# Three-bank PSUM rotation shared by per-head score halves and the small transposes, sums and logits, with reworked waits

A Trainium2 kernel in raw Bass, reviewed for correctness before it was run.

## The reference

~~~python
import numpy as np
import jax
import jax.numpy as jnp
def _softmax(x, axis=-1):
    return jax.nn.softmax(x, axis=axis)
def _gelu(x):
    return jax.nn.gelu(x, approximate=True)
def _silu(x):
    return jax.nn.silu(x)
def _sigmoid(x):
    return jax.nn.sigmoid(x)
def _layernorm(x, axis=-1, eps=1e-05):
    m = jnp.mean(x, axis=axis, keepdims=True)
    v = jnp.var(x, axis=axis, keepdims=True)
    return (x - m) / jnp.sqrt(v + eps)
def _scatter_add(tgt, idx, src, axis=0):
    return tgt.at[idx].add(src)
def _segment_sum(src, seg, n):
    return jax.ops.segment_sum(src, seg, n)
kernel_name = 'mk_sandwich_d1_jaxref_r8_5de0bf'
def setup_inputs(seed: int=0):
    np.random.seed(seed)
    _w = jnp.asarray
    def _L0_attn_setup():
        import jax, jax.numpy as jnp
        import numpy as np
        H = 16
        D = 64
        E = 128
        NEG_INF = float('-inf')
        def _layer_norm(x, g, b, eps=1e-05):
            mu = jnp.mean(x, axis=-1, keepdims=True)
            var = jnp.mean(jnp.square(x - mu), axis=-1, keepdims=True)
            return (x - mu) * jax.lax.rsqrt(var + eps) * g + b
        key = jax.random.key(seed)
        ks = jax.random.split(key, 10)
        B, S = (2, 256)
        sc_in = 1.0 / np.sqrt(E)
        sc_h = 1.0 / np.sqrt(H * D)
        return {'x': jax.random.normal(ks[0], (B, S, E), jnp.float32), 'ln_g': jnp.ones((E,), jnp.float32), 'ln_b': jnp.zeros((E,), jnp.float32), 'wq': jax.random.uniform(ks[1], (E, H * D), jnp.float32, -sc_in, sc_in), 'bq': jnp.zeros((H * D,), jnp.float32), 'wk': jax.random.uniform(ks[2], (E, H * D), jnp.float32, -sc_in, sc_in), 'bk': jnp.zeros((H * D,), jnp.float32), 'wv': jax.random.uniform(ks[3], (E, H * D), jnp.float32, -sc_in, sc_in), 'bv': jnp.zeros((H * D,), jnp.float32), 'w0': jax.random.uniform(ks[4], (H * D, E), jnp.float32, -sc_h, sc_h), 'b0': jnp.zeros((E,), jnp.float32)}
    _L0_attn_in = _L0_attn_setup()
    def _L0_ffn_setup():
        import jax, jax.numpy as jnp
        import numpy as np
        B, L, H = (32, 64, 128)
        E, R, TOP_K = (8, 16, 2)
        def _gates(cls, router_w):
            logits = jnp.einsum('bh,eh->be', cls, router_w)
            top_vals, top_idx = jax.lax.top_k(logits, TOP_K)
            mask = jnp.full_like(logits, -jnp.inf)
            rows = jnp.arange(logits.shape[0])[:, None]
            mask = mask.at[rows, top_idx].set(top_vals)
            return jax.nn.softmax(mask, axis=1)
        key = jax.random.key(seed)
        k1, k2, k3, k4 = jax.random.split(key, 4)
        x = jax.random.normal(k1, (B, L, H), dtype=jnp.float32)
        router_w = jax.random.normal(k2, (E, H), dtype=jnp.float32) * 0.02
        lora_down = jax.random.normal(k3, (E, R, H), dtype=jnp.float32) * (1.0 / np.sqrt(H))
        lora_up = jax.random.normal(k4, (E, H, R), dtype=jnp.float32) * (1.0 / np.sqrt(R))
        return {'x': x, 'router_w': router_w, 'lora_down': lora_down, 'lora_up': lora_up}
    _L0_ffn_in = _L0_ffn_setup()
    _d = {'L0_attn_x': _L0_attn_in['x'], 'L0_attn_ln_g': _L0_attn_in['ln_g'], 'L0_attn_ln_b': _L0_attn_in['ln_b'], 'L0_attn_wq': _L0_attn_in['wq'], 'L0_attn_bq': _L0_attn_in['bq'], 'L0_attn_wk': _L0_attn_in['wk'], 'L0_attn_bk': _L0_attn_in['bk'], 'L0_attn_wv': _L0_attn_in['wv'], 'L0_attn_bv': _L0_attn_in['bv'], 'L0_attn_w0': _L0_attn_in['w0'], 'L0_attn_b0': _L0_attn_in['b0'], 'L0_ffn_router_w': _L0_ffn_in['router_w'], 'L0_ffn_lora_down': _L0_ffn_in['lora_down'], 'L0_ffn_lora_up': _L0_ffn_in['lora_up']}
    _x0 = _d['L0_attn_x']
    _d['L0_attn_x'] = jax.random.normal(jax.random.fold_in(jax.random.key(seed), 1), (4, 1024, 128), dtype=_x0.dtype)
    del _x0
    return _d
def reference(L0_attn_x, L0_attn_ln_g, L0_attn_ln_b, L0_attn_wq, L0_attn_bq, L0_attn_wk, L0_attn_bk, L0_attn_wv, L0_attn_bv, L0_attn_w0, L0_attn_b0, L0_ffn_router_w, L0_ffn_lora_down, L0_ffn_lora_up):
    def _L0_attn_ref(x, ln_g, ln_b, wq, bq, wk, bk, wv, bv, w0, b0):
        import jax, jax.numpy as jnp
        import numpy as np
        H = 16
        D = 64
        E = 128
        NEG_INF = float('-inf')
        def _layer_norm(x, g, b, eps=1e-05):
            mu = jnp.mean(x, axis=-1, keepdims=True)
            var = jnp.mean(jnp.square(x - mu), axis=-1, keepdims=True)
            return (x - mu) * jax.lax.rsqrt(var + eps) * g + b
        B, S, _ = x.shape
        residual = x
        xn = _layer_norm(x, ln_g, ln_b)
        q = (xn @ wq + bq).reshape(B, S, H, D).transpose(0, 2, 1, 3)
        k = (xn @ wk + bk).reshape(B, S, H, D).transpose(0, 2, 1, 3)
        v = (xn @ wv + bv).reshape(B, S, H, D).transpose(0, 2, 1, 3)
        scores = jnp.einsum('bhqd,bhkd->bhqk', q, k) / jnp.sqrt(jnp.float32(D))
        mask = jnp.tril(jnp.ones((S, S), bool), k=-1)
        scores = jnp.where(mask, NEG_INF, scores)
        a = jax.nn.softmax(scores, axis=-1)
        h = jnp.einsum('bhqk,bhkd->bhqd', a, v)
        h = h.transpose(0, 2, 1, 3).reshape(B, S, H * D)
        return h @ w0 + b0 + residual
    def _L0_ffn_ref(x, router_w, lora_down, lora_up):
        import jax, jax.numpy as jnp
        import numpy as np
        B, L, H = (32, 64, 128)
        E, R, TOP_K = (8, 16, 2)
        def _gates(cls, router_w):
            logits = jnp.einsum('bh,eh->be', cls, router_w)
            top_vals, top_idx = jax.lax.top_k(logits, TOP_K)
            mask = jnp.full_like(logits, -jnp.inf)
            rows = jnp.arange(logits.shape[0])[:, None]
            mask = mask.at[rows, top_idx].set(top_vals)
            return jax.nn.softmax(mask, axis=1)
        gates = _gates(x[:, 0, :], router_w)
        down = jnp.einsum('blh,erh->bler', x, lora_down)
        weighted = jnp.einsum('bler,ehr,be->blh', down, lora_up, gates)
        return x + weighted
    x = L0_attn_x
    x = x + _layernorm(_L0_attn_ref(_layernorm(x, axis=-1), L0_attn_ln_g, L0_attn_ln_b, L0_attn_wq, L0_attn_bq, L0_attn_wk, L0_attn_bk, L0_attn_wv, L0_attn_bv, L0_attn_w0, L0_attn_b0), axis=-1)
    x = x + _layernorm(_L0_ffn_ref(_layernorm(x, axis=-1), L0_ffn_router_w, L0_ffn_lora_down, L0_ffn_lora_up), axis=-1)
    return x
_drawn_inputs = setup_inputs
def setup_inputs(seed=0):
    import zlib
    import numpy as np
    out = dict(_drawn_inputs(seed))
    spreads = {'L0_attn_ln_g': (1.0, 0.6),
     'L0_attn_ln_b': (0.0, 0.325),
     'L0_attn_bq': (0.0, 0.8),
     'L0_attn_bk': (0.0, 2.0),
     'L0_attn_bv': (0.0, 0.28),
     'L0_attn_b0': (0.0, 0.1)}
    factors = {'L0_attn_wq': 7.414, 'L0_attn_wk': 7.365}
    for name, (base, spread) in spreads.items():
        noise = np.random.default_rng([zlib.crc32(name.encode()), seed]).standard_normal(out[name].shape)
        drawn = base * np.exp(spread * noise) if base else spread * noise
        out[name] = jnp.asarray(drawn.astype(out[name].dtype))
    for name, factor in factors.items():
        out[name] = (out[name] * factor).astype(out[name].dtype)
    return out
~~~

## The kernel before

This version passed the check below.

Parts that the change does not touch are left out, as marked.

~~~python
import concourse.bass as bass
from concourse import mybir
from contextlib import ExitStack
def sandwich_kernel(nc, x, ln_gb, w_pairs, qk_bias, bv, w0, b0, router_t, down_t, up_r, out, sums_dram):
    fp32, fp32r, bf16 = mybir.dt.float32, mybir.dt.float32r, mybir.dt.bfloat16
    ALU = mybir.AluOpType
    ACT = mybir.ActivationFunctionType
    AX = mybir.AxisListType
    P = 128
    T, E = x.shape
    B = 4
    S = T // B
    QB = S // P
    HD = w0.shape[0]
    D = 64
    PAIRS = HD // P
    N = B * PAIRS
    HALF = S // 2
    EXPERTS = router_t.shape[1]
    RANK = P // EXPERTS
    EPS = 1e-5
    SCALE = D ** -0.5
    MASKED = -1e30
    TILES = [[(0, 7, 512, 0)], [(0, 6, 512, 0)], [(0, 5, 512, 0)],
             [(0, 1, 256, 0)], [(0, 4, 512, 0)], [(0, 3, 512, 0)], [(0, 2, 384, 0), (0, 0, 128, 384)],
             [(1, 7, 512, 0)], [(1, 6, 384, 0), (1, 4, 128, 384)], [(1, 5, 256, 0)]]
    STEPS = len(TILES)
    T_STEPS = [range(0, 3), range(3, 7), range(7, 10)]
    BLOCKS = [[(0, 512, 512, 0, False)], [(0, 0, 512, 0, True)], [(1, 512, 512, 0, False)],
# ... lines 30 to 32 left out
    BLOCK_STEPS = len(BLOCKS)
    S_STEPS = [(1, range(3, 6)), (1, range(6, 9)), (2, range(0, 3))]
    ORDER = ["STSTTS", "STTSTTS", "STSTTS"]
    RING = 5
    FIRST = [0, 7]
    LAST = [6, 9]
    SUMMED = [s for s in range(STEPS) if s not in FIRST]
    LAST_SUMS = [(N - 1, 6), (N - 1, 8), (N - 1, 9)]
    def in_width(s):
        return sum(w for _, _, w, _ in TILES[s])
    def fills(t, g):
        found = []
        c, i = divmod(t, PAIRS) if t >= 0 else (0, -1)
        after, before = 1 <= c < B and t < N, 0 <= c < B - 1 and t >= 0
        x, y = ((1, 0), (1, 0), (0, 1))[g]
        if t == -2:
            x = (1, 0, 1)[g]
        if t + 2 < N:
            found.append(((("q", t + 2, 0), ("k", t + 2, 0), ("v", (t + 2) // 2, t % 2))[g], x))
        if g == 0:
            if 2 <= t < N:
                found.append((("out", t - 2, 0), y))
            if 1 <= t < N:
                found.append((("sum", t - 1, 0), "pp"))
            if t == 0:
                found.insert(0, (("c0", 0, 0), "pp"))
        if g == 2 and -1 <= t < N - 1:
            found.insert(0, (("m", t + 1, 0), "pp"))
        if after and (i, g) == (5, 1):
            found.append((("u", c - 1, 0), y))
        if after and (i, g) == (5, 2):
            found.append((("logit", c - 1, 0), "pp"))
        if before and (i, g) == (5, 2):
            found.append((("z", c + 1, 0), y))
        if after and (i, g) == (6, 1):
            found.append((("mix", c - 1, 0), y))
        if after and (i, g) == (6, 2):
            found.append((("up", c - 1, 0), y))
        return found
    USE = {}
    count = {"pp": 0, 0: 0, 1: 0}
    filled = {}
    for t in range(-2, N):
        for g in range(3):
            filled[t, g] = dict(count)
            for use, bank in fills(t, g):
                USE[use] = (bank, count[bank])
                count[bank] += 1
    filled[N, 0] = dict(count)
    ROOT_TIMES = [(1, 1, 0, 1), (2, 0, 2, 0), (3, 2, 1, 1), (4, 1, 3, 0), (7, 2, 4, 0)]
    ctx = ExitStack()
    with ctx:
        def sb(name, shape, dt=fp32):
            return ctx.enter_context(nc.sbuf_tensor(name, shape, dt))
        def ps(name, shape, dt=fp32):
            return ctx.enter_context(nc.psum_tensor(name, shape, dt))
        def sem(name):
            return ctx.enter_context(nc.semaphore(name))
        ident = sb("ident", [P, P])
        ident_bf = sb("ident_bf", [P, P], bf16)
        ident_half = sb("ident_half", [P, 2, P], bf16)
        mask_half = sb("mask_half", [P, 2, P], bf16)
        pick = sb("pick", [P, P], bf16)
# ... lines 96 to 130 left out
        gate = sb("gate", [P, 8, EXPERTS])
        rank8 = sb("rank8", [P, 2, EXPERTS, EXPERTS])
        first_tok = sb("first_tok", [P, P])
        x_a = sb("x_a", [P, QB, E])
        y_a = sb("y_a", [P, QB, E])
        z_a = x_a
        x_b = sb("x_b", [P, QB, E])
        res_b = sb("res_b", [P, QB, E])
        u_b = sb("u_b", [P, QB, E])
        u_t = sb("u_t", [P, S])
        stats = [sb(f"stats{i}", [P, QB, 6]) for i in range(5)]
        moments = [sb(f"moments{i}", [P, QB, 4]) for i in range(5)]
        s_ps = ps("s_ps", [P, 2, HALF])
        st = [ps(f"st{i}", [P, 2, HALF]) for i in range(2)]
        both = ps("both", [P, 2, HALF])
        po, pp = both[:, 0, :], both[:, 1, :]
        s_small, s_const, s_w_high, s_w_low = (sem(n) for n in ("s_small", "s_const", "s_w_high", "s_w_low"))
        s_w = [sem("s_w_first"), sem("s_w_rest")]
        s_x = [sem("s_x_first"), sem("s_x_second")]
        s_xa, s_xb, s_cols, s_zero = sem("s_xa"), sem("s_xb"), sem("s_cols"), sem("s_zero")
        s_link, s_pool_link, s_zt_out = sem("s_link"), sem("s_pool_link"), sem("s_zt_out")
        s_least = sem("s_least")
        s_var, s_root = sem("s_var"), sem("s_root")
        s_ya0 = sem("s_ya0")
        s_ya, s_y, s_z0, s_z, s_zt = sem("s_ya"), sem("s_y"), sem("s_z0"), sem("s_z"), sem("s_zt")
        s_xt, s_xhigh, s_xlow = sem("s_xt"), sem("s_xhigh"), sem("s_xlow")
        s_r, s_x1, s_u, s_ut_out, s_first = sem("s_r"), sem("s_x1"), sem("s_u"), sem("s_ut_out"), sem("s_first")
        s_lm, s_ge, s_gate, s_dg, s_upg, s_f = (sem(n) for n in ("s_lm", "s_ge", "s_gate", "s_dg", "s_upg", "s_f"))
        s_tail_free = sem("s_tail_free")
        s_n3, s_res, s_out = sem("s_n3"), sem("s_res"), sem("s_out")
        s_last_sum, s_last_o, s_last_out, s_last_r, s_last_u, s_last_turn, s_last_logit, s_last_down, s_last_up, s_last_f, s_last = (
            sem(n) for n in ("s_last_sum", "s_last_o", "s_last_out", "s_last_r", "s_last_u", "s_last_turn",
                             "s_last_logit", "s_last_down", "s_last_up", "s_last_f", "s_last"))
        s_bvw = sem("s_bvw")
        s_fill = {bank: sem(f"s_fill_{bank}") for bank in ("pp", 0, 1)}
        s_free = {bank: sem(f"s_free_{bank}") for bank in ("pp", 0, 1)}
        s_high = sem("s_high")
        s_score, s_max, s_shift, s_shift_row = (sem(n) for n in ("s_score", "s_max", "s_shift", "s_shift_row"))
        s_st, s_exp, s_pv, s_add = sem("s_st"), sem("s_exp"), sem("s_pv"), sem("s_add")
        s_o, s_sums, s_inv, s_inv_out, s_inv_row, s_norm = (
            sem(n) for n in ("s_o", "s_sums", "s_inv", "s_inv_out", "s_inv_row", "s_norm"))
        block = ctx.enter_context(nc.Block())
        SLOTS = range(-2, N)
        ROOTS = 4
        def reach(eng, semaphore, count):
            if count > 0:
                eng.wait_ge(semaphore, count)
        def at(*use):
            bank, _ = USE[use]
            return pp[:] if bank == "pp" else st[bank][:].rearrange("p h q -> p (h q)")
        def wait_filled(eng, *use):
            bank, index = USE[use]
            eng.wait_ge(s_fill[bank], index + 1)
        def wait_taken(eng, *use):
            bank, index = USE[use]
            eng.wait_ge(s_free[bank], index + 1)
        def root_count(norm, c):
            order = ROOTS
            for b in range(B):
                for _, _, n, ahead in ROOT_TIMES:
                    of = b + 1 if ahead else b - 1
                    if 0 <= of < B and (n > 1 or of > 0):
                        order += 1
                        if (n, of) == (norm, c):
                            return order
        def tile_of(n, s):
            if s in FIRST:
                return total[:, FIRST.index(s), n % 2]
            return ring[:, ring_count(n, s) % RING]
        def ring_count(n, s):
            return n * len(SUMMED) + SUMMED.index(s)
        SUMS = sum(len(TILES[s]) for s in SUMMED)
        def sums_before(s):
            return sum(len(TILES[k]) for k in SUMMED if k < s)
        def scores_of(n, s):
            return both if n == 0 and s % 2 else s_ps
        def half_of(s):
            return TILES[s][0][0]
        @block.sync
        def _(sp):
            flat = sums_dram.rearrange("h p i -> (h p i)").rearrange("(g q) -> g q", g=4)
            def load_x(dst, c, done):
                sp.dma_start(dst[:], x[bass.ds(c * S, S), :].rearrange("(t p) e -> p t e", p=P)).then_inc(done, 16)
            def load_weights(first, count):
                sp.dma_start(wt[:, first:first + count, :],
# ... lines 216 to 224 left out
            def gather_sums(n):
                wait_taken(sp, "sum", n, 0)
                reach(sp, s_inv, n)
                for g in range(4):
# ... lines 229 to 240 left out
            for half in range(2):
                sp.dma_start(x_a[:, 4 * half:4 * half + 4, :],
                             x[bass.ds(half * HALF, HALF), :].rearrange("(t p) e -> p t e", p=P)).then_inc(s_x[half], 16)
            for dst, src in ((ln_col[:], ln_gb), (bias_col[:], qk_bias.rearrange("a p n -> p a n"))):
                sp.dma_start(dst, src).then_inc(s_cols, 16)
# ... lines 246 to 251 left out
            sp.dma_start(bv_col[:], bv.rearrange("o (a p) -> p (o a)", p=P),
                         allow_slow_non_contiguous=True).then_inc(s_small, 16)
            for t in SLOTS:
                c, i = divmod(t, PAIRS) if t >= 0 else (0, -1)
# ... lines 256 to 281 left out
        def _(pool):
            nc.gpsimd.memset(minus_half[:], -0.5)
            nc.gpsimd.memset(ident[:], 0.0)
            nc.gpsimd.memset(ident_bf[:], 0.0)
            nc.gpsimd.memset(ones[:], 1.0).then_inc(s_const, 1)
            pool.wait_ge(s_const, 1)
            nc.gpsimd.affine_select(out=ident[:], in_=ident[:], compare_op=ALU.not_equal, fill=1.0, base=0,
# ... lines 289 to 306 left out
            def shifts(n):
# ... lines 308 to 310 left out
                pool_link(nc.gpsimd.tensor_copy(shift[:, :, 0, :], least[:, :, QB:]))
                nc.gpsimd.tensor_tensor(shift[:, :, 1, :], least[:, :, QB:], shift[:, :, 0, :], ALU.subtract).then_inc(s_shift, 1)
            def start_acc(c):
                pool.wait_ge(s_ya, c + 1)
                wait_taken(pool, "c0", 0, 0)
                reach(pool, s_r, c - 1)
                nc.gpsimd.tensor_tensor(acc[c % 2][:], y_a[:], b0_row[:].unsqueeze(1).to_broadcast([P, QB, E]),
# ... lines 318 to 321 left out
            def add(n, s):
                half = half_of(s)
                pool.wait_ge(s_exp, STEPS * n + s + 1)
                pool.wait_ge(s_pv, STEPS * n + FIRST[half] + 1)
                for k, (_, _, w, col) in enumerate(TILES[s]):
                    reach(pool, s_add, SUMS * n + sums_before(s) + k)
                    so_far = total[:, half, n % 2, :, 0:w]
                    nc.gpsimd.tensor_tensor(so_far, so_far, tile_of(n, s)[:, :, col:col + w], ALU.add).then_inc(s_add, 1)
            def normalise(n):
                pool.wait_ge(s_inv_row, 32 * (n + 1))
# ... lines 332 to 341 left out
            def gate_constants():
# ... lines 343 to 346 left out
                nc.gpsimd.affine_select(out=own[:], in_=own[:], compare_op=ALU.is_ge, fill=0.0, base=RANK - 1,
                                        pattern=[[RANK, EXPERTS]], channel_multiplier=-1).then_inc(s_const, 1)
            def halves_of_masks():
                pool.wait_ge(s_const, 3)
# ... lines 351 to 406 left out
        def _(pe):
            made = {}
            def need(semaphore, count):
                if count > made.get(semaphore, 0):
                    made[semaphore] = count
                    pe.wait_ge(semaphore, count)
            def need_taken(*use):
                bank, index = USE[use]
                need(s_free[bank], index + 1)
            def next_use(use):
                bank, index = USE[use]
                need(s_free[bank], index)
            def turn_four(src, a, bank=pp):
                for j in range(4):
                    last = nc.tensor.transpose(bank[:, j * P:(j + 1) * P], src[:, 4 * a + j, :], ident[:])
                return last
            def project(weight, n):
                b, p = divmod(n, PAIRS)
                if b:
                    need_taken("z", b, 0)
                need(s_w_low, 1 if p < 2 else 2)
                use = ("qk"[weight], n, 0)
                high, low = wqk_high[:, p, weight, :], wqk_low[:, p, weight, :]
# ... lines 430 to 437 left out
            def project_v(n, part):
# ... lines 439 to 445 left out
                for a in range(4):
                    t = 4 * part + a
                    dst, tokens = at("v", n, part)[:, a * 2 * P:(a + 1) * 2 * P], slice(t * P, (t + 1) * P)
                    nc.tensor.matmul(dst, x_low[:, tokens], high, start=True, stop=False)
                    nc.tensor.matmul(dst, x_high[:, tokens], low, start=False, stop=False)
                    last = nc.tensor.matmul(dst, x_high[:, tokens], high, start=False, stop=True)
                return last
            def score(n, s):
                if s == 0:
                    need(s_high, 2 * n + 2)
                if n == 0:
                    need(s_const, 4)
                    need(s_max, s - 1)
                else:
                    need(s_max, BLOCK_STEPS * n + s)
                bank = scores_of(n, s)
                rows = [slice(h * D, (h + 1) * D) for h in range(2)]
                for i, k0, w, col, diagonal in BLOCKS[s]:
                    for h in range(2):
                        last = nc.tensor.matmul(bank[:, h, col:col + w], q_high[n % 3][rows[h], i * P:(i + 1) * P],
                                                k_high[n % 3][rows[h], k0:k0 + w], start=True, stop=not diagonal)
                    for a in range(2 * diagonal):
                        for h in range(2):
                            last = nc.tensor.matmul(bank[:, h, col:col + P], ident_half[rows[h], a, :],
                                                    mask_half[rows[h], a, :], start=False, stop=(a == 1))
                last.then_inc(s_score, 1)
            def score_t(n, s):
                half = half_of(s)
                if s == 0:
                    need_taken("k", n, 0)
                if s == 0:
                    need(s_shift_row, 32 * n + 32)
                need(s_exp, STEPS * n + s - 1)
                g = 0 if s < 3 else 1 if s < 7 else 2
                need(s_free[s % 2], filled[n, g][s % 2])
                rows = [slice(h * D, (h + 1) * D) for h in range(2)]
                b = n % 3
# ... lines 483 to 503 left out
            def weigh(n, s):
# ... lines 505 to 510 left out
                for k, (_, j, w, col) in enumerate(TILES[s]):
                    for h in range(2):
                        c0 = (n % 2) * P + h * D
                        last = nc.tensor.matmul(po[h * D:(h + 1) * D, 0:w], v_sb[(n // 2) % 2][:, j, c0:c0 + D],
                                                tile_of(n, s)[:, h, col:col + w], start=(s in FIRST),
                                                stop=(s in LAST and k + 1 == len(TILES[s])))
                last.then_inc(s_pv, 1)
            def sum_up(n):
                need(s_add, SUMS * (n + 1))
                for half in range(2):
                    for h in range(2):
                        g = 2 * half + h
                        last = nc.tensor.matmul(pp[32 * g:32 * g + 32, :], ones[:, 0:32], total[:, half, n % 2, h, :],
                                                start=True, stop=True)
                return last
            def at_half(banks, t):
                return banks[:, t // 4, t % 4 * P:(t % 4 + 1) * P]
            def sum_last(half, steps):
                if half == 0:
                    need(s_max, BLOCK_STEPS * N)
                    need(s_add, SUMS * (N - 1) + sums_before(6))
                for s in steps:
                    need(s_exp, STEPS * (N - 1) + s + 1)
                    for k, (_, j, w, col) in enumerate(TILES[s]):
                        for h in range(2):
                            last = nc.tensor.matmul(s_ps[h * D:(h + 1) * D, half, 0:w], ones[:],
                                                    tile_of(N - 1, s)[:, h, col:col + w], start=(s in FIRST),
                                                    stop=(s in LAST and k + 1 == len(TILES[s])))
                last.then_inc(s_last_sum, 1)
            def turn_shift(n):
                need(s_shift, n + 1)
                return nc.tensor.transpose(pp[:].bitcast(bf16)[0:32, 0:P], shift[:].rearrange("p h s i -> p (h s i)"),
                                           ident_bf[:])
            def project_out(n):
                need(s_norm, n + 1)
                for t in range(QB):
                    last = nc.tensor.matmul(at("out", n, 0)[:, t * P:(t + 1) * P], o_norm[:, t * P:(t + 1) * P],
                                            w0_sb[:, n % PAIRS, :], start=True, stop=True)
                return last
            def project_up(a, bank):
                for j in range(4):
                    t = 4 * a + j
                    last = nc.tensor.matmul(bank[:, j * P:(j + 1) * P], u_t[:, t * P:(t + 1) * P], both_ways[:],
                                            start=True, stop=True)
                return last
            def fill(use, bank):
# ... lines 557 to 590 left out
                elif kind == "up":
                    need_taken("u", n, 0)
                    need_taken("mix", n, 0)
                    for a in range(2):
                        last = project_up(a, dst[:, a * HALF:(a + 1) * HALF])
                last.then_inc(s_fill[bank], 1)
            need(s_const, 2)
            need(s_z0, 1)
            turn_four(z_a, 0, st[0][:, 0, :]).then_inc(s_zt, 1)
            need(s_z, 1)
            turn_four(z_a, 1, st[0][:, 1, :]).then_inc(s_xt, 1)
            for t in SLOTS:
                for g in range(3):
                    if (t, g) == (-1, 2):
                        fill(*fills(t, g)[0])
                    ahead, blocks = S_STEPS[g]
                    blocks, tiles = iter(blocks), iter(T_STEPS[g])
                    for kind in ORDER[g]:
                        s = next(blocks if kind == "S" else tiles)
                        if kind == "S" and 0 <= t + ahead < N:
                            score(t + ahead, s)
                        if kind == "T" and 0 <= t < N:
                            score_t(t, s)
                    for use, bank in fills(t, g)[(t, g) == (-1, 2):]:
                        if bank != "pp" and 0 <= t < N:
                            need(s_exp, STEPS * t + T_STEPS[g][-1] + (bank == T_STEPS[g][-1] % 2))
                        fill(use, bank)
                    if 0 <= t < N:
                        for s in T_STEPS[g]:
                            weigh(t, s)
                            if (t, s) == (N - 1, 7):
                                sum_last(0, (0, 6))
            sum_last(1, (7, 8, 9))
            b = B - 1
            need(s_exp, STEPS * N - 1)
            need(s_free[0], filled[N, 0][0])
            need(s_norm, N - 1)
            for t in range(QB):
                nc.tensor.matmul(at_half(st[0], t), o_norm[:, t * P:(t + 1) * P], w0_sb[:, (N - 2) % PAIRS, :],
                                 start=(t % 4 == 0), stop=False)
            for a in range(2):
                need(s_last_o, a + 1)
                for t in range(4 * a, 4 * a + 4):
                    last = nc.tensor.matmul(at_half(st[0], t), o_raw[(N - 1) % 2][:, t * P:(t + 1) * P],
                                            w0_sb[:, (N - 1) % PAIRS, :], start=False, stop=(t % 4 == 3))
                last.then_inc(s_last_out, 1)
            need(s_exp, STEPS * N)
            need(s_free[1], filled[N, 0][1])
            for a in range(2):
                need(s_last_u, a + 1)
                turn_four(y_a, a, st[1][:, a, :]).then_inc(s_last_turn, 1)
            need(s_first, B)
            nc.tensor.matmul(s_ps[:, 0, 0:EXPERTS], first_tok[:], router_sb[:], start=True, stop=True).then_inc(s_last_logit, 1)
            need(s_upg, B)
            nc.tensor.matmul(both[:, 0, 0:E], down_sb[:], up_gated[:], start=True, stop=True).then_inc(s_last_down, 1)
            need(s_ut_out, 2)
            need(s_dg, 1)
            for a in range(2):
                project_up(a, st[0][:, a, :]).then_inc(s_last_up, 1)
        @block.scalar
        def _(act):
            act.wait_ge(s_const, 1)
            nc.scalar.activation(inv_sums[:, 0, 0:1], ones[:, 0:1], ACT.Exp)
            lines = [0]
            def take_z(src, tokens):
                lines[0] += 1
                nc.scalar.activation(src, src, ACT.Identity, bias=ln_col[:, 1:2], scale=ln_col[:, 0:1]).then_inc(s_zt_out, 1)
                act.wait_ge(s_zt_out, lines[0])
                nc.scalar.copy(x_high[:, tokens], src).then_inc(s_xhigh, 1)
            def norm_apply(norm, dst, src, tiles):
                m = moments[norm]
# ... lines 662 to 695 left out
            def exponentials(n, s):
                w = in_width(s)
                act.wait_ge(s_st, STEPS * n + s + 1)
                if s in FIRST:
                    if n > 1:
                        wait_filled(act, "sum", n - 2, 0)
                    elif n == 1:
                        wait_taken(act, "c0", 0, 0)
                else:
                    r = ring_count(n, s) - RING
                    if r >= 0:
                        n0, k = divmod(r, len(SUMMED))
                        act.wait_ge(s_add, SUMS * n0 + sums_before(SUMMED[k]) + len(TILES[SUMMED[k]]))
                        act.wait_ge(s_pv, STEPS * n0 + SUMMED[k] + 1)
                    else:
                        act.wait_ge(s_w_low, 2)
                nc.scalar.activation(tile_of(n, s)[:, :, 0:w], st[s % 2][:, :, 0:w], ACT.Exp,
                                     scale=SCALE).then_inc(s_exp, 1)
            def take_o(n, half):
                act.wait_ge(s_pv, STEPS * n + LAST[half] + 1)
                reach(act, s_norm, n - 1)
                nc.scalar.copy(o_raw[n % 2][:, half * HALF:(half + 1) * HALF], po[:]).then_inc(s_o, 1)
            def spread_first():
                nc.scalar.copy(first_tok[:], u_t[:, 0:1].to_broadcast([P, P])).then_inc(s_first, 1)
            def exp_logits(c):
                act.wait_ge(s_lm, c + 1)
                nc.scalar.activation(gate[:, 2, :], gate[:, 0, :], ACT.Exp, bias=gate[:, 1, 0:1]).then_inc(s_ge, 1)
            def gate_up(c):
                if c == 0:
                    act.wait_ge(s_small, 16 * 6)
                act.wait_ge(s_gate, c + 1)
                nc.scalar.activation(up_gated[:], up_sb[:], ACT.Copy, scale=gate[:, 7, 0:1]).then_inc(s_upg, 1)
            def take(use, bank):
                kind, n, part = use
# ... lines 730 to 738 left out
                elif kind == "v":
                    reach(act, s_pv, STEPS * (2 * n - 2))
                    last = nc.scalar.copy(v_sb[n % 2][:, 4 * part:4 * part + 4, :], src.rearrange("p (a c) -> p a c", a=4))
                    last.then_inc(s_free[bank], 1)
                elif kind == "m":
                    reach(act, s_shift_row, 32 * n)
                    nc.scalar.copy(shift_t[:], src.bitcast(bf16)[0:32, 0:P]).then_inc(s_free[bank], 1)
                elif kind == "sum":
                    reach(act, s_sums, 64 * n)
                    nc.scalar.copy(sums_row[:], src).then_inc(s_free[bank], 1)
                elif kind == "z":
                    take_z(src, slice(0, S))
                elif kind == "u":
                    nc.scalar.copy(u_t[:], src).then_inc(s_free[bank], 1)
                    wait_taken(act, *use)
                    spread_first()
                elif kind == "mix":
                    nc.scalar.copy(both_ways[:], src[:, 0:E]).then_inc(s_free[bank], 1)
            act.wait_ge(s_root, 1)
            act.wait_ge(s_x[0], 16)
# ... lines 759 to 807 left out
            for a in range(2):
                act.wait_ge(s_last_turn, a + 1)
                nc.scalar.copy(u_t[:, a * HALF:(a + 1) * HALF], st[1][:, a, :]).then_inc(s_ut_out, 1)
                if a == 0:
                    act.wait_ge(s_ut_out, 1)
                    spread_first()
            exp_logits(b)
            gate_up(b)
            act.wait_ge(s_last_down, 1)
            nc.scalar.copy(both_ways[:], both[:, 0, 0:E]).then_inc(s_dg, 1)
            for a, tiles in enumerate((low, high)):
                act.wait_ge(s_root, count + 5 + a)
                norm_apply(4, y_a, y_a, tiles).then_inc(s_last_f, 1)
        @block.vector
        def _(dve):
            links = [0]
            def link(ins):
                links[0] += 1
                ins.then_inc(s_link, 1)
                dve.wait_ge(s_link, links[0])
            def norm_stats(norm, src, tiles):
                m = moments[norm]
                for t in tiles:
                    last = nc.vector.bn_stats(stats[norm][:, t, :], src[:, t, :])
                link(last)
                for t in tiles:
                    last = nc.vector.bn_aggr(m[:, t, 0:2], stats[norm][:, t, :])
                link(last)
                mean, variance = (m[:, tiles[0]:tiles[-1] + 1, a:a + 1].rearrange("p t o -> p (t o)") for a in range(2))
                nc.vector.tensor_scalar(mean, mean, -1.0, None, ALU.mult)
                return nc.vector.tensor_scalar(variance, variance, EPS, None, ALU.add)
            def maxima(n, s):
                dve.wait_ge(s_score, BLOCK_STEPS * n + s + 1)
                bank = scores_of(n, s)
                if s == 0:
                    reach(dve, s_least, n)
                if s == 6:
                    reach(dve, s_shift, n)
                    last = nc.vector.tensor_reduce(least[:, :, 5:15:9], bank[:].rearrange("p h (a k) -> p h a k", a=2), AX.X,
                                                   ALU.max, negate=True)
                else:
                    for i, k0, w, col, diagonal in BLOCKS[s]:
                        a = 2 * i + diagonal if i < 4 else i + 8
                        last = nc.vector.tensor_reduce(least[:, :, a:a + 1], bank[:, :, col:col + w], AX.X, ALU.max,
                                                       negate=True)
                last.then_inc(s_max, 1)
            def least_of_two(n):
                dve.wait_ge(s_max, BLOCK_STEPS * (n + 1))
                reach(dve, s_shift, n)
                nc.vector.tensor_reduce(least[:, :, QB:QB + 4], least[:, :, 0:QB].rearrange("p h (i a) -> p h i a", a=2), AX.X,
                                        ALU.min).then_inc(s_least, 1)
            def take_logits(bank, free, count):
                nc.vector.tensor_copy(gate[:, 0, :], bank).then_inc(free, 1)
                dve.wait_ge(free, count)
                nc.vector.tensor_reduce(gate[:, 1, 0:1], gate[:, 0, :], AX.X, ALU.max, negate=True).then_inc(s_lm, 1)
            def rank_logits(b):
                if b == 0:
                    dve.wait_ge(s_const, 5)
                mine = gate[:, 0, :].unsqueeze(2).to_broadcast([P, EXPERTS, EXPERTS])
                others = gate[:, 0, :].unsqueeze(1).to_broadcast([P, EXPERTS, EXPERTS])
                nc.vector.tensor_tensor(rank8[:, 1], others, mine, ALU.is_gt)
# ... lines 869 to 884 left out
            def take(use, bank):
# ... lines 886 to 889 left out
                if kind in ("q", "k"):
                    high, low, w = (q_high, q_low, 0) if kind == "q" else (k_high, k_low, 1)
                    dve.wait_ge(s_high, 2 * n + w + 1)
                    nc.vector.scalar_tensor_tensor(out=low[n % 3][:], in0=src, scalar=bias_col[:, n % PAIRS, w:w + 1],
                                                   in1=high[n % 3][:].bitcast(fp32), op0=ALU.add,
                                                   op1=ALU.subtract).then_inc(s_free[bank], 1)
                    return
                if kind == "z":
                    dve.wait_ge(s_xhigh, n + 2)
                    nc.vector.tensor_tensor(x_low[:], src, x_high[:].bitcast(fp32), ALU.subtract).then_inc(s_free[bank], 1)
                    return
                wait_filled(dve, *use)
                if kind == "out":
# ... lines 903 to 905 left out
                    a = acc[n // PAIRS % 2][:]
                    nc.vector.tensor_tensor(a, src.rearrange("p (j e) -> p j e", e=E), a, ALU.add).then_inc(s_free[bank], 1)
                elif kind == "c0":
                    dve.wait_ge(s_small, 16 * 6)
                    nc.vector.tensor_copy(down_sb[:], src[:, E:E + P])
                    nc.vector.tensor_tensor(b0_row[:], src[:, 0:E], b0_row[:], ALU.add).then_inc(s_free[bank], 1)
                elif kind == "logit":
                    take_logits(src[:, 0:EXPERTS], s_free[bank], USE[use][1] + 1)
                elif kind == "up":
                    for a in range(2):
                        last = take_up(a, src[:, a * HALF:(a + 1) * HALF])
                    last.then_inc(s_free[bank], 1)
            def high_w(pairs, count):
                dve.wait_ge(s_w[count], 16)
# ... lines 920 to 970 left out
            for t in SLOTS:
                c, i = divmod(t, PAIRS) if t >= 0 else (0, -1)
                for g in range(3):
                    ahead, blocks = S_STEPS[g]
                    for k, s in enumerate(blocks):
                        if 0 <= t + ahead < N:
                            maxima(t + ahead, s)
                        if (g, k) == (1, 0) and t >= 1:
                            dve.wait_ge(s_sums, 64 * t)
                            reach(dve, s_inv_out, 16 * (t - 1))
                            nc.vector.reciprocal(inv_sums[:], sums[:]).then_inc(s_inv, 1)
                    if g == 1 and -1 <= t < N - 1:
                        least_of_two(t + 1)
                    if t >= 0:
# ... lines 985 to 989 left out
                        if 0 <= c - 2 < B - 1:
                            after_scores(c - 2, place + 3 * PAIRS)
                    for use, bank in fills(t, g):
                        take(use, bank)
            b = B - 1
            mine = o_raw[(N - 1) % 2]
            for a, src in enumerate((mine[:, 0:HALF], po[:])):
                half = slice(a * HALF, (a + 1) * HALF)
                dve.wait_ge(s_last_sum, a + 1)
                link(nc.vector.reciprocal(u_t[:, half], s_ps[:, a, :]))
                dve.wait_ge(s_o, 2 * N - 1)
                dve.wait_ge(s_pv, STEPS * N - 3 * (1 - a))
                nc.vector.tensor_tensor(mine[:, half], src, u_t[:, half], ALU.mult).then_inc(s_last_o, 1)
            wait_taken(dve, "out", N - 3, 0)
            for a, tiles in enumerate((low, high)):
                dve.wait_ge(s_last_out, a + 1)
                rows = acc[b % 2][:, 4 * a:4 * a + 4, :]
                link(nc.vector.tensor_tensor(rows, st[0][:, a, :].rearrange("p (j e) -> p j e", e=E), rows, ALU.add))
                norm_stats(2, acc[b % 2], tiles).then_inc(s_var, 1)
            dve.wait_ge(s_xa, 16 * B)
            for a, tiles in enumerate((low, high)):
                dve.wait_ge(s_last_r, a + 1)
                rows = slice(4 * a, 4 * a + 4)
                link(nc.vector.tensor_tensor(x_a[:, rows, :], x_a[:, rows, :], y_a[:, rows, :], ALU.add))
                norm_stats(3, x_a, tiles).then_inc(s_var, 1)
            dve.wait_ge(s_last_logit, 1)
            take_logits(s_ps[:, 0, 0:EXPERTS], s_tail_free, 1)
            rank_logits(b)
            make_gate(b)
            for a, tiles in enumerate((low, high)):
                dve.wait_ge(s_last_up, a + 1)
                rows = y_a[:, 4 * a:4 * a + 4, :]
                link(nc.vector.tensor_tensor(rows, st[0][:, a, :].rearrange("p (j e) -> p j e", e=E), rows, ALU.add))
                norm_stats(4, y_a, tiles).then_inc(s_var, 1)
            for a in range(2):
                dve.wait_ge(s_last_f, a + 1)
                rows = slice(4 * a, 4 * a + 4)
                nc.vector.tensor_tensor(y_a[:, rows, :], y_a[:, rows, :], x_a[:, rows, :], ALU.add).then_inc(s_last, 1)
def kernel(**inputs):
    import numpy as np
# ... lines 1030 to 1054 left out
    args = {n: nc.dram_tensor(n, v.shape, mb.dt.from_np(v.dtype), kind="ExternalInput").ap() for n, v in arrays.items()}
    out = nc.dram_tensor("out", arrays["x"].shape, f32, kind="ExternalOutput").ap()
    sums = nc.dram_tensor("sums_dram", (2, 128, 8), f32).ap()
# ... lines 1058 to 1061 left out
~~~

## The change

The eight PSUM banks are divided anew. A three-bank tensor `sc` replaces the two-bank `s_ps` and the separate `pp` bank, and `po` gets its own bank. Each head's half of a score block and each small use (`sum`, `c0`, `m`, `logit`) takes the next of three spots in the order in which the tensor engine issues them. A user waits only for the previous holder of its own spot, so a new score block can start while older halves are still being reduced. The maxima are taken and signalled per head, and `sum` moves to the front of its fill list.

~~~diff
--- before.py
+++ after.py
@@ -52,34 +52,46 @@
         if g == 0:
             if 2 <= t < N:
                 found.append((("out", t - 2, 0), y))
             if 1 <= t < N:
-                found.append((("sum", t - 1, 0), "pp"))
+                found.insert(0, (("sum", t - 1, 0), "sc"))
             if t == 0:
-                found.insert(0, (("c0", 0, 0), "pp"))
+                found.insert(0, (("c0", 0, 0), "sc"))
         if g == 2 and -1 <= t < N - 1:
-            found.insert(0, (("m", t + 1, 0), "pp"))
+            found.insert(0, (("m", t + 1, 0), "sc"))
         if after and (i, g) == (5, 1):
             found.append((("u", c - 1, 0), y))
         if after and (i, g) == (5, 2):
-            found.append((("logit", c - 1, 0), "pp"))
+            found.append((("logit", c - 1, 0), "sc"))
         if before and (i, g) == (5, 2):
             found.append((("z", c + 1, 0), y))
         if after and (i, g) == (6, 1):
             found.append((("mix", c - 1, 0), y))
         if after and (i, g) == (6, 2):
             found.append((("up", c - 1, 0), y))
         return found
     USE = {}
-    count = {"pp": 0, 0: 0, 1: 0}
+    count = {"sc": 0, 0: 0, 1: 0}
     filled = {}
     for t in range(-2, N):
         for g in range(3):
             filled[t, g] = dict(count)
             for use, bank in fills(t, g):
                 USE[use] = (bank, count[bank])
                 count[bank] += 1
     filled[N, 0] = dict(count)
+    SPOT, BEFORE, holder = {}, {}, {}
+    for t in range(-2, N):
+        for g in range(3):
+            ahead, blocks = S_STEPS[g]
+            scores = [("S", t + ahead, s, h) for s in blocks for h in range(2) if 0 <= t + ahead < N]
+            small = [use for use, bank in fills(t, g) if bank == "sc"]
+            for user in small + scores if (t, g) == (-1, 2) else scores + small:
+                SPOT[user] = len(SPOT) % 3
+                BEFORE[user] = holder.get(SPOT[user])
+                holder[SPOT[user]] = user
+    def halves(n, s, h):
+        return 2 * (BLOCK_STEPS * n + s) + h + 1
     ROOT_TIMES = [(1, 1, 0, 1), (2, 0, 2, 0), (3, 2, 1, 1), (4, 1, 3, 0), (7, 2, 4, 0)]
     ctx = ExitStack()
     with ctx:
         def sb(name, shape, dt=fp32):
@@ -139,12 +151,11 @@
         u_b = sb("u_b", [P, QB, E])
         u_t = sb("u_t", [P, S])
         stats = [sb(f"stats{i}", [P, QB, 6]) for i in range(5)]
         moments = [sb(f"moments{i}", [P, QB, 4]) for i in range(5)]
-        s_ps = ps("s_ps", [P, 2, HALF])
+        sc = ps("sc", [P, 3, HALF])
         st = [ps(f"st{i}", [P, 2, HALF]) for i in range(2)]
-        both = ps("both", [P, 2, HALF])
-        po, pp = both[:, 0, :], both[:, 1, :]
+        po = ps("po", [P, HALF])
         s_small, s_const, s_w_high, s_w_low = (sem(n) for n in ("s_small", "s_const", "s_w_high", "s_w_low"))
         s_w = [sem("s_w_first"), sem("s_w_rest")]
         s_x = [sem("s_x_first"), sem("s_x_second")]
         s_xa, s_xb, s_cols, s_zero = sem("s_xa"), sem("s_xb"), sem("s_cols"), sem("s_zero")
@@ -161,10 +172,10 @@
         s_last_sum, s_last_o, s_last_out, s_last_r, s_last_u, s_last_turn, s_last_logit, s_last_down, s_last_up, s_last_f, s_last = (
             sem(n) for n in ("s_last_sum", "s_last_o", "s_last_out", "s_last_r", "s_last_u", "s_last_turn",
                              "s_last_logit", "s_last_down", "s_last_up", "s_last_f", "s_last"))
         s_bvw = sem("s_bvw")
-        s_fill = {bank: sem(f"s_fill_{bank}") for bank in ("pp", 0, 1)}
-        s_free = {bank: sem(f"s_free_{bank}") for bank in ("pp", 0, 1)}
+        s_fill = {bank: sem(f"s_fill_{bank}") for bank in ("sc", 0, 1)}
+        s_free = {bank: sem(f"s_free_{bank}") for bank in ("sc", 0, 1)}
         s_high = sem("s_high")
         s_score, s_max, s_shift, s_shift_row = (sem(n) for n in ("s_score", "s_max", "s_shift", "s_shift_row"))
         s_st, s_exp, s_pv, s_add = sem("s_st"), sem("s_exp"), sem("s_pv"), sem("s_add")
         s_o, s_sums, s_inv, s_inv_out, s_inv_row, s_norm = (
@@ -176,9 +187,9 @@
             if count > 0:
                 eng.wait_ge(semaphore, count)
         def at(*use):
             bank, _ = USE[use]
-            return pp[:] if bank == "pp" else st[bank][:].rearrange("p h q -> p (h q)")
+            return sc[:, SPOT[use], :] if bank == "sc" else st[bank][:].rearrange("p h q -> p (h q)")
         def wait_filled(eng, *use):
             bank, index = USE[use]
             eng.wait_ge(s_fill[bank], index + 1)
         def wait_taken(eng, *use):
@@ -201,10 +212,8 @@
             return n * len(SUMMED) + SUMMED.index(s)
         SUMS = sum(len(TILES[s]) for s in SUMMED)
         def sums_before(s):
             return sum(len(TILES[k]) for k in SUMMED if k < s)
-        def scores_of(n, s):
-            return both if n == 0 and s % 2 else s_ps
         def half_of(s):
             return TILES[s][0][0]
         @block.sync
         def _(sp):
@@ -414,10 +423,19 @@
                 bank, index = USE[use]
                 need(s_free[bank], index + 1)
             def next_use(use):
                 bank, index = USE[use]
-                need(s_free[bank], index)
-            def turn_four(src, a, bank=pp):
+                if bank == "sc":
+                    next_spot(use)
+                else:
+                    need(s_free[bank], index)
+            def next_spot(user):
+                held = BEFORE[user]
+                if held is not None and held[0] == "S":
+                    need(s_max, halves(*held[1:]))
+                elif held is not None:
+                    need_taken(*held)
+            def turn_four(src, a, bank):
                 for j in range(4):
                     last = nc.tensor.transpose(bank[:, j * P:(j + 1) * P], src[:, 4 * a + j, :], ident[:])
                 return last
             def project(weight, n):
@@ -454,20 +472,19 @@
                 if s == 0:
                     need(s_high, 2 * n + 2)
                 if n == 0:
                     need(s_const, 4)
-                    need(s_max, s - 1)
-                else:
-                    need(s_max, BLOCK_STEPS * n + s)
-                bank = scores_of(n, s)
+                for h in range(2):
+                    next_spot(("S", n, s, h))
+                banks = [sc[:, SPOT["S", n, s, h], :] for h in range(2)]
                 rows = [slice(h * D, (h + 1) * D) for h in range(2)]
                 for i, k0, w, col, diagonal in BLOCKS[s]:
                     for h in range(2):
-                        last = nc.tensor.matmul(bank[:, h, col:col + w], q_high[n % 3][rows[h], i * P:(i + 1) * P],
+                        last = nc.tensor.matmul(banks[h][:, col:col + w], q_high[n % 3][rows[h], i * P:(i + 1) * P],
                                                 k_high[n % 3][rows[h], k0:k0 + w], start=True, stop=not diagonal)
                     for a in range(2 * diagonal):
                         for h in range(2):
-                            last = nc.tensor.matmul(bank[:, h, col:col + P], ident_half[rows[h], a, :],
+                            last = nc.tensor.matmul(banks[h][:, col:col + P], ident_half[rows[h], a, :],
                                                     mask_half[rows[h], a, :], start=False, stop=(a == 1))
                 last.then_inc(s_score, 1)
             def score_t(n, s):
                 half = half_of(s)
@@ -519,28 +536,28 @@
                 need(s_add, SUMS * (n + 1))
                 for half in range(2):
                     for h in range(2):
                         g = 2 * half + h
-                        last = nc.tensor.matmul(pp[32 * g:32 * g + 32, :], ones[:, 0:32], total[:, half, n % 2, h, :],
+                        last = nc.tensor.matmul(at("sum", n, 0)[32 * g:32 * g + 32, :], ones[:, 0:32], total[:, half, n % 2, h, :],
                                                 start=True, stop=True)
                 return last
             def at_half(banks, t):
                 return banks[:, t // 4, t % 4 * P:(t % 4 + 1) * P]
             def sum_last(half, steps):
                 if half == 0:
-                    need(s_max, BLOCK_STEPS * N)
+                    need(s_max, 2 * BLOCK_STEPS * N)
                     need(s_add, SUMS * (N - 1) + sums_before(6))
                 for s in steps:
                     need(s_exp, STEPS * (N - 1) + s + 1)
                     for k, (_, j, w, col) in enumerate(TILES[s]):
                         for h in range(2):
-                            last = nc.tensor.matmul(s_ps[h * D:(h + 1) * D, half, 0:w], ones[:],
+                            last = nc.tensor.matmul(sc[h * D:(h + 1) * D, half, 0:w], ones[:],
                                                     tile_of(N - 1, s)[:, h, col:col + w], start=(s in FIRST),
                                                     stop=(s in LAST and k + 1 == len(TILES[s])))
                 last.then_inc(s_last_sum, 1)
             def turn_shift(n):
                 need(s_shift, n + 1)
-                return nc.tensor.transpose(pp[:].bitcast(bf16)[0:32, 0:P], shift[:].rearrange("p h s i -> p (h s i)"),
+                return nc.tensor.transpose(at("m", n, 0).bitcast(bf16)[0:32, 0:P], shift[:].rearrange("p h s i -> p (h s i)"),
                                            ident_bf[:])
             def project_out(n):
                 need(s_norm, n + 1)
                 for t in range(QB):
@@ -611,9 +628,9 @@
                             score(t + ahead, s)
                         if kind == "T" and 0 <= t < N:
                             score_t(t, s)
                     for use, bank in fills(t, g)[(t, g) == (-1, 2):]:
-                        if bank != "pp" and 0 <= t < N:
+                        if bank != "sc" and 0 <= t < N:
                             need(s_exp, STEPS * t + T_STEPS[g][-1] + (bank == T_STEPS[g][-1] % 2))
                         fill(use, bank)
                     if 0 <= t < N:
                         for s in T_STEPS[g]:
@@ -639,11 +656,11 @@
             for a in range(2):
                 need(s_last_u, a + 1)
                 turn_four(y_a, a, st[1][:, a, :]).then_inc(s_last_turn, 1)
             need(s_first, B)
-            nc.tensor.matmul(s_ps[:, 0, 0:EXPERTS], first_tok[:], router_sb[:], start=True, stop=True).then_inc(s_last_logit, 1)
+            nc.tensor.matmul(sc[:, 0, 0:EXPERTS], first_tok[:], router_sb[:], start=True, stop=True).then_inc(s_last_logit, 1)
             need(s_upg, B)
-            nc.tensor.matmul(both[:, 0, 0:E], down_sb[:], up_gated[:], start=True, stop=True).then_inc(s_last_down, 1)
+            nc.tensor.matmul(sc[:, 2, 0:E], down_sb[:], up_gated[:], start=True, stop=True).then_inc(s_last_down, 1)
             need(s_ut_out, 2)
             need(s_dg, 1)
             for a in range(2):
                 project_up(a, st[0][:, a, :]).then_inc(s_last_up, 1)
@@ -813,9 +830,9 @@
                     spread_first()
             exp_logits(b)
             gate_up(b)
             act.wait_ge(s_last_down, 1)
-            nc.scalar.copy(both_ways[:], both[:, 0, 0:E]).then_inc(s_dg, 1)
+            nc.scalar.copy(both_ways[:], sc[:, 2, 0:E]).then_inc(s_dg, 1)
             for a, tiles in enumerate((low, high)):
                 act.wait_ge(s_root, count + 5 + a)
                 norm_apply(4, y_a, y_a, tiles).then_inc(s_last_f, 1)
         @block.vector
@@ -837,23 +854,25 @@
                 nc.vector.tensor_scalar(mean, mean, -1.0, None, ALU.mult)
                 return nc.vector.tensor_scalar(variance, variance, EPS, None, ALU.add)
             def maxima(n, s):
                 dve.wait_ge(s_score, BLOCK_STEPS * n + s + 1)
-                bank = scores_of(n, s)
                 if s == 0:
                     reach(dve, s_least, n)
                 if s == 6:
                     reach(dve, s_shift, n)
-                    last = nc.vector.tensor_reduce(least[:, :, 5:15:9], bank[:].rearrange("p h (a k) -> p h a k", a=2), AX.X,
-                                                   ALU.max, negate=True)
-                else:
-                    for i, k0, w, col, diagonal in BLOCKS[s]:
-                        a = 2 * i + diagonal if i < 4 else i + 8
-                        last = nc.vector.tensor_reduce(least[:, :, a:a + 1], bank[:, :, col:col + w], AX.X, ALU.max,
-                                                       negate=True)
-                last.then_inc(s_max, 1)
+                for h in range(2):
+                    bank = sc[:, SPOT["S", n, s, h], :]
+                    if s == 6:
+                        last = nc.vector.tensor_reduce(least[:, h, 5:15:9], bank.rearrange("p (a k) -> p a k", a=2), AX.X,
+                                                       ALU.max, negate=True)
+                    else:
+                        for i, k0, w, col, diagonal in BLOCKS[s]:
+                            a = 2 * i + diagonal if i < 4 else i + 8
+                            last = nc.vector.tensor_reduce(least[:, h, a:a + 1], bank[:, col:col + w], AX.X, ALU.max,
+                                                           negate=True)
+                    last.then_inc(s_max, 1)
             def least_of_two(n):
-                dve.wait_ge(s_max, BLOCK_STEPS * (n + 1))
+                dve.wait_ge(s_max, 2 * BLOCK_STEPS * (n + 1))
                 reach(dve, s_shift, n)
                 nc.vector.tensor_reduce(least[:, :, QB:QB + 4], least[:, :, 0:QB].rearrange("p h (i a) -> p h i a", a=2), AX.X,
                                         ALU.min).then_inc(s_least, 1)
             def take_logits(bank, free, count):
@@ -995,9 +1014,9 @@
             mine = o_raw[(N - 1) % 2]
             for a, src in enumerate((mine[:, 0:HALF], po[:])):
                 half = slice(a * HALF, (a + 1) * HALF)
                 dve.wait_ge(s_last_sum, a + 1)
-                link(nc.vector.reciprocal(u_t[:, half], s_ps[:, a, :]))
+                link(nc.vector.reciprocal(u_t[:, half], sc[:, a, :]))
                 dve.wait_ge(s_o, 2 * N - 1)
                 dve.wait_ge(s_pv, STEPS * N - 3 * (1 - a))
                 nc.vector.tensor_tensor(mine[:, half], src, u_t[:, half], ALU.mult).then_inc(s_last_o, 1)
             wait_taken(dve, "out", N - 3, 0)
@@ -1012,9 +1031,9 @@
                 rows = slice(4 * a, 4 * a + 4)
                 link(nc.vector.tensor_tensor(x_a[:, rows, :], x_a[:, rows, :], y_a[:, rows, :], ALU.add))
                 norm_stats(3, x_a, tiles).then_inc(s_var, 1)
             dve.wait_ge(s_last_logit, 1)
-            take_logits(s_ps[:, 0, 0:EXPERTS], s_tail_free, 1)
+            take_logits(sc[:, 0, 0:EXPERTS], s_tail_free, 1)
             rank_logits(b)
             make_gate(b)
             for a, tiles in enumerate((low, high)):
                 dve.wait_ge(s_last_up, a + 1)
~~~

## The check

The check is the build for the chip, then a run in the instruction-level simulator with its race detector on. The run must end, and the outputs must be finite and agree with the reference within bounds. The ways it can end:

A. it passes
B. a data race: two accesses to the same memory (SBUF, PSUM or DRAM) that nothing orders, a PSUM bank conflict among them
C. a semaphore race: a wait that different increments can meet, or an increment or clear that is not ordered with a wait and can change what the wait sees
D. deadlock or hang: instructions wait on each other for ever, whether the build finds the cycle, the simulator stops, or the run times out
E. NaN or inf turns up in an output or on the way
F. wrong values: finite, but they differ from the reference by more than the check allows
G. a read of memory that was never written or still holds another tile's data, or an access out of bounds
H. the build refuses the kernel: no space, an operand or instruction that the hardware rules do not allow, or a check of the builder such as low-precision accumulation
I. the chip stops the program with an error

## The review, before the run

**PSUM space.** `sc` takes 3 banks, the two `st` tensors 4 and `po` 1, which is exactly 8. Each spot is 512 fp32, one bank. This fits.

**Spot order.** `SPOT` is numbered scores first and then small uses, with `m` first at (-1, 2). The PE loop issues in that order. The right-hand side `len(SPOT) % 3` is evaluated before the insertion, so numbering starts at 0.

**`s_max`.** It is raised twice per `maxima`, by DVE alone and in order. `halves(n, s, h)`, `least_of_two` and `sum_last` all use the doubled count. Safe.

**Reduction shapes.** `[P, w]` goes to `[P, 1]`, and for `s == 6` `[P, 2, 256]` goes to `[P, 2]`. Fine.

**Moved `sum`.** PE, ACT and DVE all walk the same `fills` list. `sum_up(t-1)` needs only Pool adds whose exponentials and `weigh` were issued in slot t-1. No cycle found.

**Tail.**
- There are 576 score halves and 67 small uses, so `sum(30)` is user 642, in spot 0. `sum_last(0, ...)` overwrites spot 0.
- The ACT copy of `sum(30)` belongs to group (31, 0). It should precede the exponentials that `weigh(31, 7)` waits for.
- `m(31)` is in spot 2 and was taken before `score_t(31, 0)` could pass `s_shift_row`. The reuse of `sc[:, 2, 0:E]` is therefore ordered.

**`s_free["sc"]`, the doubtful place.** One counter covers all three spots. ACT raises it for `m` and `sum`; DVE raises it for `c0` and `logit`. Waits name a use by `index + 1`, which is sound only if takes happen in index order.

In the old version `need(s_free[bank], index)` forced this, because no small use was filled until the previous one was taken. `next_use` now calls `next_spot` for `sc`, which waits only for the holder three users back. Each change of engine has to be checked:

- `m(0)` (ACT) then `c0` (DVE): `score_t(0, 0)` waits for `s_shift_row`, which depends on `m(0)` being taken. It precedes the fill of `c0`. Ordered.
- `c0` (DVE) then `m(1)` (ACT): `S(1,7,0)` inherits `c0`'s spot and waits for it before `m(1)` is filled. Ordered.
- `logit(0)` (DVE) then `sum(13)` (ACT): `S(15,4,0)` inherits the logit spot and waits first. Ordered.
- `m(14)` (ACT) then `logit(0)` (DVE), both in group (13, 2): nothing found that orders them.

For the last pair, 28 small uses come before `m(14)`: 14 `m`, one `c0` and 13 `sum`. So `m(14)` has index 28 and its wait value is 29; `logit(0)` has index 29 and its wait value is 30. They are users 304 and 305, in spots 1 and 2.

The fill of `logit` inherits its spot from `S(15,2,0)`, so it waits for a DVE maximum and not for `m(14)`. The `v` fill between them waits for `s_exp` 139, an exponential that ACT would naturally issue before it takes `m`. `s_first` comes from the `u` take one group earlier.

DVE may therefore run `nc.vector.tensor_copy(gate[:, 0, :], bank).then_inc(free, 1)` before ACT has copied `m(14)` into `shift_t`. The counter then reaches 29 through the wrong increment.

Score (15, 3), half 1, inherits spot 1 and issues `need_taken("m", 14, 0)`, a wait for 29. Either increment can meet it. PE could then overwrite the bank that ACT is still reading. Any wait for `m(14)` before `shift_t` is sent on has the same weakness. The pattern returns at t = 21 and t = 29.

In simulated time ACT probably arrives first, so values may be right and nothing hangs. The ambiguity of the wait remains for the race detector. A per-spot or per-engine semaphore, or a wait for `m` before the logit fill, would close it.

**Not visible.** Left-out lines might still name `pp` or `s_ps`, call `turn_four` without a bank, or wait on the old `s_max` scale. Nothing shown suggests this.

**Least trust:** `s_free["sc"]` at `m` followed by `logit`.

A 20%, B 10%, C 59%, D 4%, E 1%, F 2%, G 1%, H 2%, I 1%

Forecast: C.

## The result

The version failed with a semaphore race.

~~~text
SemaphoreRace: DVE (I-14958) increments semaphore 157:s_free_sc from 29 to 30 and is not ordered after SP (I-292)'s wait for it >= 29, which can be met by Activation (I-12832) (incremented it to 29) and also by this update: on hardware the wait may pass after either.
~~~

## The repair

A later version passed the same check. Against the failing version:

~~~diff
--- before.py
+++ after.py
@@ -418,22 +418,21 @@
             def need(semaphore, count):
                 if count > made.get(semaphore, 0):
                     made[semaphore] = count
                     pe.wait_ge(semaphore, count)
             def need_taken(*use):
                 bank, index = USE[use]
                 need(s_free[bank], index + 1)
             def next_use(use):
                 bank, index = USE[use]
+                need(s_free[bank], index)
                 if bank == "sc":
                     next_spot(use)
-                else:
-                    need(s_free[bank], index)
             def next_spot(user):
                 held = BEFORE[user]
                 if held is not None and held[0] == "S":
                     need(s_max, halves(*held[1:]))
                 elif held is not None:
                     need_taken(*held)
             def turn_four(src, a, bank):
                 for j in range(4):
                     last = nc.tensor.transpose(bank[:, j * P:(j + 1) * P], src[:, 4 * a + j, :], ident[:])
~~~

## Why

**The fault.** `s_free["sc"]` is one counter for all the small uses of the three-bank tensor, but two engines raise it. ACT raises it when it takes `m` and `sum`. DVE raises it when it takes `c0` and `logit`. A waiter names a use only by a value, `eng.wait_ge(s_free[bank], index + 1)`. That names one use only if the takes happen in index order.

Before the change, `next_use` held `need(s_free[bank], index)`. PE did not fill use k+1 until use k was taken, so the takes formed a chain. The change sends the `sc` bank to `next_spot(use)` alone. That waits for the previous holder of the same spot, which is three users back and often a score half. The chain between consecutive small uses is gone.

**The arithmetic.** `m(0)` has index 0 and `c0` has index 1. After that each slot t up to t = 13 puts `sum(t-1)` at index 2t+1 (from t = 1) and `m(t+1)` at index 2t+2. At t = 13, with c = 1 and i = 5, `sum(12)` has index 27 and `m(14)` has index 28. `logit(0)` follows in the same group with index 29. A wait for `m(14)` is therefore a wait for 29, and the take of `logit(0)` is the step from 29 to 30.

In PE order, group (13, 2) fills `m(14)`, then a `v` half, then `logit(0)`. `m(14)` is user 304, in spot 1; `logit(0)` is user 305, in spot 2. `next_spot` for the logit waits for `S(15,2,0)`, user 302, through `s_max`. That says nothing about ACT's copy of `m(14)`.

DVE may therefore run `nc.vector.tensor_copy(gate[:, 0, :], bank).then_inc(free, 1)` while the counter is still 28. The wait for 29 would then pass on the logit's increment.

This is the tool's message. SP waits for `>= 29`, Activation "incremented it to 29" in this run, and DVE's update "from 29 to 30" is not ordered after the wait. The SP line that waits is among the lines left out. The value 29 identifies it as a wait for `m(14)`.

**The repair.** `need(s_free[bank], index)` now stands before the `if bank == "sc"` test, and the `else` branch is gone. PE waits for 29 before it fills `logit(0)`. DVE cannot take the logit before that fill, so its increment always comes after ACT's. When it comes, 29 has already been reached, and only the take of `m(14)` can meet the wait.

The same argument covers every consecutive pair of small uses. It cures the race and does not merely silence the checker. `next_spot(use)` stays and is still needed, because a spot's previous holder may be a score half, which `s_free` does not count. The score halves keep the looser rotation, since `score` calls `next_spot` directly. The repair touches nothing else.

**Not settled.** The message names one SP wait. PE's own wait for `m(14)`, inherited by `S(15,3,1)` from spot 1, has the same weakness by the code but was not reported. The same pattern stands at t = 21 and t = 29. The message covers neither. Whether DVE would ever get ahead of ACT in practice is not shown.

## On a chip

The fault could do harm on a chip: if ACT were late, a waiter could use `shift_t` before the copy of `m(14)` was done, and PE could write the bank ACT is still reading. The tool message says that on hardware the wait may pass after either increment, and the Trainium skill's PSUM page says that a TensorE write against a ScalarE read of one bank and quadrant raises a collision error and spoils data. In the run shown ACT came first, and nothing shows how often DVE would win.

## The review in hindsight

The forecast was C and the cause was right. The deciding step was to list each place where the engine that raises `s_free["sc"]` changes and to ask what orders that pair. Three pairs were closed by a named wait, and for `m(14)` then `logit(0)` the review found "nothing found that orders them". The indices 28 and 29 and the wait value 29 match the tool's numbers exactly.

The review put PE's wait at score (15, 3) first, while the tool named SP's. Its sentence "Any wait for `m(14)` before `shift_t` is sent on has the same weakness" covers the SP wait, whose line is left out. One of the proposed cures, "a wait for `m` before the logit fill", is what the repair does for all small uses.

## What to carry to other kernels

When several engines raise one counting semaphore, a wait for value k names the k-th event only if every increment after the k-th is ordered after the first k. If a change loosens a wait that served as back-pressure on a buffer, check whether that wait also kept the increments of a shared counter in order. For each wait, list the increments that it counts and those that it does not, and find for each uncounted one what orders it after all the counted ones; where nothing does, restore the chain or use a per-spot semaphore or, where compute instructions make the increments as here, a per-engine one.
